# A change to a kernel

A Trainium2 kernel in Tile for eight cores. Each change is traced through the code before it is run; then its result is given, and at the end why.

## The inputs

From the reference program:

~~~python
kernel_name = 'mk_flamingo_gated_d2_seqx_r4_e1defa'
~~~

The reference program's inputs, by name, type and shape, before any split over the cores:

~~~text
x: bfloat16 [8, 256, 512]
ctx_2048: bfloat16 [8, 256, 512]
g_xattn: bfloat16 [2]
g_ffn: bfloat16 [2]
L0_xattn_ssm_kernel: bfloat16 [32, 512]
L0_xattn_D: bfloat16 [32]
L0_ffn_router_w: bfloat16 [8, 512]
L0_ffn_gate_w: bfloat16 [8, 512, 352]
L0_ffn_up_w: bfloat16 [8, 512, 352]
L0_ffn_down_w: bfloat16 [8, 352, 512]
L0_ffn_s_gate_w: bfloat16 [512, 704]
L0_ffn_s_gate_b: bfloat16 [704]
L0_ffn_s_up_w: bfloat16 [512, 704]
L0_ffn_s_up_b: bfloat16 [704]
L0_ffn_s_down_w: bfloat16 [704, 512]
L0_ffn_s_down_b: bfloat16 [512]
L1_xattn_Wq: bfloat16 [512, 512]
L1_xattn_Wg: bfloat16 [512, 512]
L1_xattn_bg: bfloat16 [512]
L1_xattn_Wkv: bfloat16 [1024, 512]
L1_xattn_Wo: bfloat16 [512, 512]
L1_ffn_gamma: bfloat16 [512]
L1_ffn_beta: bfloat16 [512]
L1_ffn_mu: bfloat16 [512, 16, 128]
L1_ffn_scale: bfloat16 [1]
L1_ffn_W1: bfloat16 [16, 512, 128]
L1_ffn_b1: bfloat16 [16, 128]
L1_ffn_W2: bfloat16 [16, 128, 512]
L1_ffn_b2: bfloat16 [16, 512]
~~~

## The kernel

This version passes the check below.

~~~python
import concourse.bass as bass
import concourse.tile as tile
from concourse import mybir
from concourse.masks import make_identity
F = mybir.dt.float32
B = mybir.dt.bfloat16
ACT = mybir.ActivationFunctionType
ALU = mybir.AluOpType
AX = mybir.AxisListType
CORES = ("core_a", "core_b", "hbm")
def input_shard_spec():
    return {"x": (CORES, None, None), "ctx_2048": (CORES, None, None)}
def mk(ap, dims, off=0):
    return bass.AP(ap.tensor, ap.offset + off, [list(ap.ap[0])] + [list(d) for d in dims])
def dram(h, dims, off=0):
    ap = h if isinstance(h, bass.AP) else h[:]
    return bass.AP(ap.tensor, ap.offset + off, [list(d) for d in dims])
def kernel(tc, ins, outs):
    nc = tc.nc
    V, S, G, T, Y = nc.vector, nc.scalar, nc.gpsimd, nc.tensor, nc.sync
    CAP = 96
    PE, SP = mybir.EngineType.PE, mybir.EngineType.SP
    with (
        tc.sbuf_pool(name="cst", bufs=1) as cst,
        tc.sbuf_pool(name="act", bufs=1) as act,
        tc.sbuf_pool(name="wrk", bufs=3) as wrk,
        tc.sbuf_pool(name="big", bufs=1) as big,
        tc.sbuf_pool(name="wexp", bufs=3) as wexp,
        tc.tile_pool(name="ps", bufs=6, space=bass.MemoryType.PSUM) as ps,
        tc.tile_pool(name="pacc", bufs=1, space=bass.MemoryType.PSUM) as pacc,
        tc.tile_pool(name="dr", bufs=1, space=bass.MemoryType.DRAM) as dr,
        tc.manual_schedule(engines={PE, SP}),
    ):
        def psum(shape=(128, 512), dt=F):
            return ps.tile(list(shape), dt, tag="mm", name="mm")
        def load(dst, src):
            Y.dma_start(out=dst, in_=src)
        kp = cst.tile([32, 640], B, name="kp")
        V.memset(kp[:, 0:128], 0.0)
        load(kp[:, 128:640], ins["L0_xattn_ssm_kernel"][:, :])
        dcol = cst.tile([32, 1], B, name="dcol")
        load(dcol[:], dram(ins["L0_xattn_D"], [[1, 32], [1, 1]]))
        xin = act.tile([128, 2, 512], B, name="xin")
        S.dma_start(out=xin[:], in_=ins["x"][0].rearrange("(t p) l -> p t l", p=128))
        cin = act.tile([128, 2, 512], B, name="cin", tag="cin")
        S.dma_start(out=cin[:], in_=ins["ctx_2048"][0].rearrange("(t p) l -> p t l", p=128))
        wkv = act.tile([128, 8, 512], B, name="wkv", tag="wkv")
        load(wkv[:], ins["L1_xattn_Wkv"].rearrange("(o p) d -> p o d", p=128))
        kpd = dr.tile([32, 640], B, name="kpd")
        V.tensor_add(out=kp[:, 128:129], in0=kp[:, 128:129], in1=dcol[:])
        load(kpd[:], kp[:])
        idf = cst.tile([128, 128], F, name="idf")
        make_identity(nc, idf[:])
        idb = cst.tile([128, 128], B, name="idb")
        V.tensor_copy(out=idb[:], in_=idf[:])
        ones = cst.tile([128, 128], B, name="ones")
        V.memset(ones[:], 1.0)
        mhalf = cst.tile([128, 16], F, name="mhalf")
        V.memset(mhalf[:], -0.5)
        tri = cst.tile([128, 128], B, name="tri")
        V.memset(tri[:], 1.0)
        G.affine_select(out=tri[:], in_=tri[:], pattern=[[1, 128]], compare_op=ALU.is_gt, fill=0.0, base=0, channel_multiplier=-1)
        bd = cst.tile([128, 4, 32], F, name="bd")
        V.memset(bd[:], 1.0)
        G.affine_select(out=bd[:], in_=bd[:], pattern=[[-32, 4], [0, 32]], compare_op=ALU.is_ge, fill=0.0, base=0, channel_multiplier=1)
        G.affine_select(out=bd[:], in_=bd[:], pattern=[[32, 4], [0, 32]], compare_op=ALU.is_ge, fill=0.0, base=31, channel_multiplier=-1)
        selc = cst.tile([128, 16, 16], B, name="selc")
        V.memset(selc[:], 1.0)
        G.affine_select(out=selc[:], in_=selc[:], pattern=[[-1, 16], [1, 16]], compare_op=ALU.is_equal, fill=0.0, base=0, channel_multiplier=0)
        io = cst.tile([128, CAP], F, name="io")
        G.iota(io[:], pattern=[[1, CAP]], base=-1000, channel_multiplier=0, allow_small_or_imprecise_dtypes=True)
        TT = []
        for g in range(8):
            t = big.tile([128, 4, 512], B, tag="w4k", name=f"T{g}", bufs=12)
            load(t[:], dram(kpd[:], [[1, 128], [640, 4], [1, 512]], g * 4 * 640 + 1))
            TT.append(t)
        gts = cst.tile([128, 8], B, name="gts")
        load(gts[:, 0:2], dram(ins["g_xattn"], [[0, 128], [1, 2]]))
        load(gts[:, 2:4], dram(ins["g_ffn"], [[0, 128], [1, 2]]))
        load(gts[:, 4:5], dram(ins["L1_ffn_scale"], [[0, 128], [1, 1]]))
        tg = cst.tile([128, 4], F, name="tg")
        S.activation(tg[:], gts[:, 0:4], ACT.Tanh)
        rows = cst.tile([16, 128], B, name="rows")
        V.memset(rows[:], 0.0)
        for j, nm in enumerate(("L0_ffn_s_gate_b", "L0_ffn_s_up_b")):
            for e in range(2):
                r0 = j * 6 + e * 3
                load(rows[r0:r0 + 2, :], dram(ins[nm], [[128, 2], [1, 128]], e * 352))
                load(rows[r0 + 2:r0 + 3, 0:96], dram(ins[nm], [[96, 1], [1, 96]], e * 352 + 256))
        load(rows[12:16, :], dram(ins["L1_xattn_bg"], [[128, 4], [1, 128]]))
        rw = cst.tile([8, 512], B, name="rw")
        load(rw[:], ins["L0_ffn_router_w"][:, :])
        sdb = cst.tile([1, 512], B, name="sdb")
        load(sdb[:], dram(ins["L0_ffn_s_down_b"], [[512, 1], [1, 512]]))
        EW = {}
        def load_expert(e):
            ew = wexp.tile([128, 2, 4, 352], B, name="ew")
            ed = wexp.tile([128, 3, 512], B, name="ed")
            if e < 0:
                c0 = (e + 2) * 352
                gw, uw = (ins[n][:, c0:c0 + 352] for n in ("L0_ffn_s_gate_w", "L0_ffn_s_up_w"))
                dw = ins["L0_ffn_s_down_w"][c0:c0 + 352, :]
            else:
                gw, uw, dw = (ins[n][e] for n in ("L0_ffn_gate_w", "L0_ffn_up_w", "L0_ffn_down_w"))
            load(ew[:, 0], gw.rearrange("(k p) i -> p k i", p=128))
            load(ew[:, 1], uw.rearrange("(k p) i -> p k i", p=128))
            load(ed[:, 0:2, :], dw[0:256, :].rearrange("(k p) d -> p k d", p=128))
            load(ed[0:96, 2, :], dw[256:352, :])
            EW[e] = (ew, ed)
        load_expert(-2)
        load_expert(-1)
        load_expert(0)
        def ln_stats(src):
            st = wrk.tile([128, 6], F, name="st")
            V.bn_stats(st[:], src)
            mv = wrk.tile([128, 2], F, name="mv")
            V.bn_aggr(mv[:], st[:])
            rstd = wrk.tile([128, 1], F, name="rstd")
            V.tensor_scalar_add(out=rstd[:], in0=mv[:, 1:2], scalar1=1e-5)
            G.tensor_tensor(out=rstd[:], in0=rstd[:], in1=mhalf[:, 0:1], op=ALU.pow)
            return mv, rstd
        def wtrans(wt, src, o0, kk):
            pw = psum((128, 2, 512), B)
            for k2 in range(2):
                k = kk * 2 + k2
                for o in range(4):
                    T.transpose(pw[:, k2, o * 128:(o + 1) * 128], src[:, o0 + o, k * 128:(k + 1) * 128], idb[:])
            S.copy(out=wt[:, kk * 2:kk * 2 + 2, :], in_=pw[:])
        def phi(pin, out, n):
            mn = wrk.tile([128, n], F, name="mn", tag="f512", bufs=4)
            V.tensor_scalar_min(out=mn[:], in0=pin, scalar1=0.0)
            ex = wrk.tile([128, n], F, name="ex", tag="f512", bufs=4)
            S.activation(ex[:], mn[:], ACT.Exp)
            V.scalar_tensor_tensor(out=out, in0=pin, scalar=0.0, in1=ex[:], op0=ALU.max, op1=ALU.add)
        qx = act.tile([128, 32, 4, 16], F, name="qx", tag="q8")
        qn = act.tile([128, 2, 512], F, name="xf", tag="xf")
        for t in range(2):
            mv, rstd = ln_stats(xin[:, t, :])
            V.tensor_scalar(qn[:, t, :], xin[:, t, :], mv[:, 0:1], rstd[:], ALU.subtract, ALU.mult)
        crev = act.tile([128, 2, 4, 128], B, name="crev", tag="kf")
        for t in range(2):
            V.tensor_copy(out=crev[:, t], in_=mk(cin[:, t], [[128, 4], [-1, 128]], 127))
        cT_ = act.tile([128, 4, 256], B, name="ctxT")
        kx = act.tile([128, 32, 4, 16], B, name="kx", tag="kx")
        P = act.tile([128, 32, 4, 52], B, name="P", tag="p13")
        Z = act.tile([128, 4, 8, 256], B, name="Z", tag="z16")
        x1 = act.tile([128, 2, 512], F, name="x1", tag="x1")
        pk = psum((128, 4, 256), B)
        for t in range(2):
            for lb in range(4):
                T.transpose(pk[:, lb, t * 128:(t + 1) * 128], crev[:, t, lb, :], idb[:])
        pkv = pk[:].rearrange("p b (h i) -> p h b i", i=8)
        for hh in range(2):
            hs = slice(hh * 16, hh * 16 + 16)
            (V.tensor_copy if hh == 0 else S.copy)(out=kx[:, hs, :, 3:11], in_=pkv[:, hs])
            V.tensor_copy(out=kx[:, hs, :, 11:15], in_=kx[:, hs, :, 3:7])
            V.tensor_copy(out=kx[:, hs, :, 0:3], in_=kx[:, hs, :, 8:11])
        for t in range(2):
            pq = psum((128, 4, 128), F)
            for lb in range(4):
                T.transpose(pq[:, lb, :], qn[:, t, lb * 128:(lb + 1) * 128], idf[:])
            hs = slice(t * 16, t * 16 + 16)
            S.copy(out=qx[:, hs, :, 3:11], in_=pq[:].rearrange("p b (h i) -> p h b i", i=8))
            G.tensor_copy(out=qx[:, hs, :, 11:15], in_=qx[:, hs, :, 3:7])
            G.tensor_copy(out=qx[:, hs, :, 0:3], in_=qx[:, hs, :, 8:11])
        pc_ = psum((128, 4, 256), B)
        for lb in range(4):
            for t in range(2):
                T.transpose(pc_[:, lb, t * 128:(t + 1) * 128], cin[:, t, lb * 128:(lb + 1) * 128], idb[:])
        S.copy(out=cT_[:], in_=pc_[:])
        def products(g):
            e = G if g in (2, 4, 6) else V
            kv = kx[:, g * 4:g * 4 + 4]
            pp = P[:, g * 4:g * 4 + 4]
            e.tensor_mul(out=mk(pp, [[52, 16], [1, 8]]), in0=mk(kv, [[16, 16], [1, 8]], 3), in1=mk(kv, [[16, 16], [1, 8]], 3))
            e.tensor_mul(
                out=mk(pp, [[52, 16], [11, 4], [1, 11]], 8),
                in0=mk(kv, [[16, 16], [0, 4], [1, 11]]),
                in1=mk(kv, [[16, 16], [1, 4], [1, 11]], 1),
            )
        def conv(h0):
            py = psum((128, 416))
            for j in range(2):
                hd = h0 + j
                for d in range(4):
                    T.matmul(
                        py[:, j * 208 + d * 52:(j + 1) * 208],
                        lhsT=TT[hd // 4][:, hd % 4, d * 128:(d + 1) * 128],
                        rhs=mk(P[:, hd], [[1, (4 - d) * 52]]),
                        start=(d == 0), stop=(d == 3),
                    )
            V.tensor_mul(
                out=mk(Z[:], [[8, 2], [2048, 4], [256, 5], [1, 8]], h0 * 8),
                in0=mk(py[:], [[208, 2], [52, 4], [11, 5], [1, 8]]),
                in1=mk(qx[:, h0:h0 + 2], [[64, 2], [16, 4], [1, 5], [1, 8]], 3),
            )
            V.tensor_mul(
                out=mk(Z[:], [[8, 2], [2048, 4], [256, 3], [1, 8]], 5 * 256 + h0 * 8),
                in0=mk(py[:], [[208, 2], [52, 4], [10, 3], [1, 8]], 10),
                in1=mk(qx[:, h0:h0 + 2], [[64, 2], [16, 4], [-1, 3], [1, 8]], 2),
            )
        def reduce_(t):
            po = pacc.tile([128, 512], F, name=f"acc{t}", tag=f"acc{t}")
            for lb in range(4):
                for d in range(8):
                    T.matmul(po[:, lb * 128:(lb + 1) * 128], lhsT=Z[:, lb, d, t * 128:(t + 1) * 128], rhs=idb[:], start=(d == 0), stop=(d == 7))
            V.scalar_tensor_tensor(out=x1[:, t, :], in0=po[:], scalar=tg[:, 0:1], in1=xin[:, t, :], op0=ALU.mult, op1=ALU.add)
        xnT = act.tile([128, 4, 256], B, name="xnT", tag="xnT")
        xnTf = act.tile([128, 4, 256], F, name="xnTf", tag="xnTf")
        xnf = act.tile([128, 2, 512], F, name="xf", tag="xf")
        xnb = act.tile([128, 2, 512], B, name="xnb")
        def ln_moe(t):
            mv, rstd = ln_stats(x1[:, t, :])
            V.tensor_scalar(xnf[:, t, :], x1[:, t, :], mv[:, 0:1], rstd[:], ALU.subtract, ALU.mult)
            G.tensor_copy(out=xnb[:, t, :], in_=xnf[:, t, :])
        def ln_moe_T(t):
            px = psum((128, 4, 128))
            for k in range(4):
                T.transpose(px[:, k, :], xnf[:, t, k * 128:(k + 1) * 128], idf[:])
            S.copy(out=xnT[:, :, t * 128:(t + 1) * 128], in_=px[:])
            V.tensor_copy(out=xnTf[:, :, t * 128:(t + 1) * 128], in_=px[:])
        wkT = act.tile([128, 4, 512], B, name="wkT", tag="wT0")
        wvT = act.tile([128, 4, 512], B, name="wvT", tag="wT1")
        products(0)
        products(1)
        for g in range(8):
            if g + 2 < 8:
                products(g + 2)
            conv(g * 4)
            conv(g * 4 + 2)
            if g < 4:
                wtrans((wkT, wvT)[g // 2], wkv, (g // 2) * 4, g % 2)
            if g == 4:
                reduce_(0)
                ln_moe(0)
            if g == 6:
                ln_moe_T(0)
        pv = psum((128, 16), B)
        T.transpose(pv[:], rows[:], idb[0:16, 0:16])
        cols = cst.tile([128, 16], F, name="cols")
        S.copy(out=cols[:], in_=pv[:])
        bgh = cst.tile([128, 4], F, name="bgh")
        G.tensor_scalar_mul(out=bgh[:], in0=cols[:, 12:16], scalar1=0.5)
        prw = psum((128, 4, 8), B)
        for k in range(4):
            T.transpose(prw[:, k, :], rw[:, k * 128:(k + 1) * 128], idb[0:8, 0:8])
        rwT = cst.tile([128, 4, 8], F, name="rwT")
        S.copy(out=rwT[:], in_=prw[:])
        reduce_(1)
        ln_moe(1)
        kf = act.tile([128, 2, 512], B, name="kf", tag="kf")
        vf = act.tile([128, 2, 512], B, name="vf", tag="vf")
        for t in range(2):
            pkk = psum()
            pvv = psum()
            for lb in range(4):
                T.matmul(pkk[:], lhsT=cT_[:, lb, t * 128:(t + 1) * 128], rhs=wkT[:, lb, :], start=(lb == 0), stop=(lb == 3))
            for lb in range(4):
                T.matmul(pvv[:], lhsT=cT_[:, lb, t * 128:(t + 1) * 128], rhs=wvT[:, lb, :], start=(lb == 0), stop=(lb == 3))
            phi(pkk[:], kf[:, t, :], 512)
            S.copy(out=vf[:, t, :], in_=pvv[:])
        ln_moe_T(1)
        acc = [pacc.tile([128, 512], F, name=f"acc{t}", tag=f"acc{t}") for t in range(2)]
        for t in range(2):
            T.matmul(acc[t][:], lhsT=ones[0:1, :], rhs=sdb[:], start=True, stop=False)
        def shared_up(e):
            ew, _ = EW[e]
            hh = wrk.tile([128, 3, 256], B, name="hh", bufs=2)
            for it in range(3):
                n = 128 if it < 2 else 96
                pg = psum((128, 2, 256))
                for w in range(2):
                    for k in range(4):
                        T.matmul(pg[0:n, w, :], lhsT=ew[:, w, k, it * 128:it * 128 + n], rhs=xnT[:, k, :], start=(k == 0), stop=(k == 3))
                sl = wrk.tile([128, 256], B, name="sl")
                ci = (e + 2) * 3 + it
                S.activation(sl[0:n], pg[0:n, 0, :], ACT.Silu, bias=cols[0:n, ci:ci + 1])
                V.scalar_tensor_tensor(out=hh[0:n, it, :], in0=pg[0:n, 1, :], scalar=cols[0:n, 6 + ci:7 + ci], in1=sl[0:n], op0=ALU.add, op1=ALU.mult)
            return hh
        def shared_down(e, hh):
            _, ed = EW[e]
            for it in range(3):
                n = 128 if it < 2 else 96
                for t in range(2):
                    T.matmul(acc[t][:], lhsT=hh[0:n, it, t * 128:(t + 1) * 128], rhs=ed[0:n, it, :], start=False, stop=False)
        pl = psum((128, 2, 8))
        for t in range(2):
            for k in range(4):
                T.matmul(pl[:, t, :], lhsT=xnTf[:, k, t * 128:(t + 1) * 128], rhs=rwT[:, k, :], start=(k == 0), stop=(k == 3))
        lg = cst.tile([128, 2, 8], F, name="lg")
        V.tensor_copy(out=lg[:], in_=pl[:])
        m8 = cst.tile([128, 2, 8], F, name="m8")
        for t in range(2):
            V.max(m8[:, t, :], lg[:, t, :])
        mk2 = cst.tile([128, 2, 8], B, name="mk2")
        V.tensor_tensor(out=mk2[:], in0=lg[:], in1=mk(m8[:], [[8, 2], [0, 8]], 1), op=ALU.is_ge)
        hs0 = shared_up(-2)
        ppos = psum((128, 2, 8))
        T.matmul(ppos[:, 0, :], lhsT=tri[:], rhs=mk2[:, 0, :], start=True, stop=True)
        T.matmul(ppos[:, 1, :], lhsT=ones[:], rhs=mk2[:, 0, :], start=True, stop=False)
        T.matmul(ppos[:, 1, :], lhsT=tri[:], rhs=mk2[:, 1, :], start=False, stop=True)
        sv = cst.tile([128, 2, 8], F, name="sv")
        V.scalar_tensor_tensor(out=sv[:], in0=mk2[:], scalar=-1000.0, in1=ppos[:], op0=ALU.mult, op1=ALU.add)
        GG = act.tile([128, 2, 2, 8, CAP], B, name="GG", tag="z16")
        for t in range(2):
            V.tensor_tensor(out=GG[:, 0, t], in0=mk(io[:], [[0, 8], [1, CAP]]), in1=mk(sv[:, t], [[1, 8], [0, CAP]]), op=ALU.is_equal)
        dl = cst.tile([128, 2], F, name="dl")
        V.tensor_sub(out=dl[:], in0=m8[:, :, 0], in1=m8[:, :, 1])
        th = cst.tile([128, 2], F, name="th")
        S.activation(th[:], dl[:], ACT.Tanh, scale=0.5)
        c2 = cst.tile([128, 2], F, name="c2")
        V.tensor_scalar(c2[:], th[:], -0.5, 0.5, ALU.mult, ALU.add)
        cw = cst.tile([128, 2, 8], F, name="cw")
        ca = cst.tile([128, 2, 8], F, name="ca")
        V.tensor_tensor(out=ca[:], in0=lg[:], in1=mk(m8[:], [[8, 2], [0, 8]]), op=ALU.is_ge)
        V.tensor_mul(out=ca[:], in0=ca[:], in1=mk(th[:], [[1, 2], [0, 8]]))
        V.tensor_mul(out=cw[:], in0=mk2[:], in1=mk(c2[:], [[1, 2], [0, 8]]))
        V.tensor_add(out=cw[:], in0=cw[:], in1=ca[:])
        for t in range(2):
            G.tensor_mul(out=GG[:, 1, t], in0=GG[:, 0, t], in1=mk(cw[:, t], [[1, 8], [0, CAP]]))
        hs1 = shared_up(-1)
        shared_down(-2, hs0)
        load_expert(1)
        shared_down(-1, hs1)
        load_expert(2)
        xg = act.tile([128, 4, 8, CAP], B, name="xg", tag="p13")
        for half in range(2):
            for k in range(4):
                pgt = psum((128, 4, CAP))
                for t in range(2):
                    T.matmul(pgt[:], lhsT=xnb[:, t, k * 128:(k + 1) * 128], rhs=GG[:, 0, t, half * 4:half * 4 + 4, :], start=(t == 0), stop=(t == 1))
                (S.copy if k % 2 else V.tensor_copy)(out=xg[:, k, half * 4:half * 4 + 4, :], in_=pgt[:])
        Sbd = act.tile([128, 4, 128], B, name="Sbd")
        Kbd = act.tile([128, 4, 128], B, name="Kbd")
        p1 = psum((128, 4, 128))
        p2 = psum((128, 4, 128))
        for o in range(4):
            for t in range(2):
                T.matmul(p1[:, o, :], lhsT=kf[:, t, o * 128:(o + 1) * 128], rhs=vf[:, t, o * 128:(o + 1) * 128], start=(t == 0), stop=(t == 1))
            for t in range(2):
                T.matmul(p2[:, o, :], lhsT=kf[:, t, o * 128:(o + 1) * 128], rhs=ones[:], start=(t == 0), stop=(t == 1))
        bdv = mk(bd[:], [[0, 4], [1, 128]])
        V.scalar_tensor_tensor(out=Sbd[:], in0=p1[:], scalar=0.5, in1=bdv, op0=ALU.mult, op1=ALU.mult)
        V.tensor_mul(out=Kbd[:], in0=p2[:], in1=bdv)
        ST = act.tile([128, 8, 256], B, name="ST", tag="xf")
        for e4 in range(2):
            pst = psum((128, 4, 256), B)
            for j in range(4):
                for t in range(2):
                    T.transpose(pst[0:CAP, j, t * 128:(t + 1) * 128], GG[:, 1, t, e4 * 4 + j, :], idb[:])
            S.copy(out=ST[0:CAP, e4 * 4:e4 * 4 + 4, :], in_=pst[0:CAP])
        def ex_up(e):
            ew, _ = EW[e]
            pg = psum((128, 3, CAP))
            pu = psum((128, 3, CAP))
            for w, pp in ((0, pg), (1, pu)):
                for it in range(3):
                    n = 128 if it < 2 else 96
                    for k in range(4):
                        T.matmul(pp[0:n, it, :], lhsT=ew[:, w, k, it * 128:it * 128 + n], rhs=xg[:, k, e, :], start=(k == 0), stop=(k == 3))
            sl = wrk.tile([128, 3, CAP], B, name="sle", tag="sle", bufs=2)
            hh = wrk.tile([128, 3, CAP], B, name="hhe", tag="hhe", bufs=2)
            S.activation(sl[:, 0:2], pg[:, 0:2], ACT.Silu)
            S.activation(sl[0:96, 2], pg[0:96, 2], ACT.Silu)
            V.tensor_mul(out=hh[:, 0:2], in0=pu[:, 0:2], in1=sl[:, 0:2])
            V.tensor_mul(out=hh[0:96, 2], in0=pu[0:96, 2], in1=sl[0:96, 2])
            return hh
        def ex_down(e, hh):
            _, ed = EW[e]
            py = psum()
            for it in range(3):
                n = 128 if it < 2 else 96
                T.matmul(py[0:CAP], lhsT=hh[0:n, it, :], rhs=ed[0:n, it, :], start=(it == 0), stop=(it == 2))
            ye = wrk.tile([128, 512], B, name="ye", bufs=2)
            (S.copy if e % 2 else V.tensor_copy)(out=ye[0:CAP], in_=py[0:CAP])
            return ye
        def ex_scatter(e, ye):
            for t in range(2):
                T.matmul(acc[t][:], lhsT=ST[0:CAP, e, t * 128:(t + 1) * 128], rhs=ye[0:CAP], start=False, stop=(e == 7))
        wqT = act.tile([128, 4, 512], B, name="wqT", tag="wT0")
        wgT = act.tile([128, 4, 512], B, name="wgT", tag="wT1")
        woT = act.tile([128, 4, 512], B, name="woT", tag="wT2")
        hprev = ex_up(0)
        yprev = None
        for e in range(8):
            if e + 3 < 8:
                load_expert(e + 3)
            if e == 0:
                wqg = act.tile([128, 8, 512], B, name="wkv", tag="wkv")
                load(wqg[:, 0:4, :], ins["L1_xattn_Wq"].rearrange("(o p) d -> p o d", p=128))
                load(wqg[:, 4:8, :], ins["L1_xattn_Wg"].rearrange("(o p) d -> p o d", p=128))
            if e == 2:
                wo_ = act.tile([128, 4, 512], B, name="wo_", tag="kx")
                load(wo_[:], ins["L1_xattn_Wo"].rearrange("(o p) d -> p o d", p=128))
            hnext = ex_up(e + 1) if e < 7 else None
            y = ex_down(e, hprev)
            if e in (1, 2):
                wtrans(wqT, wqg, 0, e - 1)
            if e in (3, 4):
                wtrans(wgT, wqg, 4, e - 3)
            if e in (5, 6):
                wtrans(woT, wo_, 0, e - 5)
            if yprev is not None:
                ex_scatter(e - 1, yprev)
            yprev, hprev = y, hnext
        ex_scatter(7, yprev)
        x2 = act.tile([128, 2, 512], F, name="x2")
        for t in range(2):
            V.scalar_tensor_tensor(out=x2[:, t, :], in0=acc[t][:], scalar=tg[:, 2:3], in1=x1[:, t, :], op0=ALU.mult, op1=ALU.add)
        mu, w1, w2 = [], [], []
        musrc = ins["L1_ffn_mu"].rearrange("(p k) e s -> p k (e s)", k=4)
        for k in range(4):
            t = big.tile([128, 2048], B, tag="w4k", name=f"mu{k}", bufs=12)
            load(t[:], musrc[:, k, :])
            mu.append(t)
        gam = cst.tile([128, 512], B, name="gam")
        load(gam[:], dram(ins["L1_ffn_gamma"], [[0, 128], [1, 512]]))
        bet = cst.tile([128, 512], B, name="bet")
        load(bet[:], dram(ins["L1_ffn_beta"], [[0, 128], [1, 512]]))
        b1r = cst.tile([1, 2048], B, name="b1r")
        load(b1r[:], dram(ins["L1_ffn_b1"], [[2048, 1], [1, 2048]]))
        b2t = cst.tile([16, 512], B, name="b2t")
        load(b2t[:], ins["L1_ffn_b2"][:, :])
        for g in range(4):
            t = big.tile([128, 4, 4, 128], B, tag="w4k", name=f"w1{g}", bufs=12)
            load(t[:], ins["L1_ffn_W1"][g * 4:g * 4 + 4].rearrange("e (p k) h -> p e k h", k=4))
            w1.append(t)
        for g in range(4):
            t = big.tile([128, 4, 512], B, tag="w4k", name=f"w2{g}", bufs=12)
            load(t[:], ins["L1_ffn_W2"][g * 4:g * 4 + 4].rearrange("e h d -> h e d"))
            w2.append(t)
        def ln_T(xs):
            xT = act.tile([128, 4, 256], B, name="xnT", tag="xnT")
            for t in range(2):
                mv, rstd = ln_stats(xs[:, t, :])
                xb = wrk.tile([128, 512], B, name="xb", bufs=2)
                V.tensor_scalar(xb[:], xs[:, t, :], mv[:, 0:1], rstd[:], ALU.subtract, ALU.mult)
                px = psum((128, 4, 128), B)
                for k in range(4):
                    T.transpose(px[:, k, :], xb[:, k * 128:(k + 1) * 128], idb[:])
                S.copy(out=xT[:, :, t * 128:(t + 1) * 128], in_=px[:])
            return xT
        xcT = ln_T(x2)
        qT = act.tile([128, 4, 256], B, name="qT", tag="kf")
        agT = act.tile([128, 4, 256], B, name="agT", tag="vf")
        thts = []
        for o2 in range(2):
            pq = psum((128, 2, 256))
            pg = psum((128, 2, 256))
            for j in range(2):
                o = o2 * 2 + j
                for k in range(4):
                    T.matmul(pq[:, j, :], lhsT=wqT[:, k, o * 128:(o + 1) * 128], rhs=xcT[:, k, :], start=(k == 0), stop=(k == 3))
            phi(mk(pq[:], [[1, 512]]), mk(qT[:, o2 * 2:o2 * 2 + 2, :], [[1, 512]]), 512)
            for j in range(2):
                o = o2 * 2 + j
                for k in range(4):
                    T.matmul(pg[:, j, :], lhsT=wgT[:, k, o * 128:(o + 1) * 128], rhs=xcT[:, k, :], start=(k == 0), stop=(k == 3))
            tht = wrk.tile([128, 2, 256], F, name="tht", tag="tht", bufs=2)
            for j in range(2):
                S.activation(tht[:, j, :], pg[:, j, :], ACT.Tanh, bias=bgh[:, o2 * 2 + j:o2 * 2 + j + 1], scale=0.5)
            thts.append(tht)
        for o2 in range(2):
            pn = psum((128, 2, 256))
            pd = psum((128, 2, 256))
            for j in range(2):
                o = o2 * 2 + j
                T.matmul(pn[:, j, :], lhsT=Sbd[:, o, :], rhs=qT[:, o, :], start=True, stop=True)
                T.matmul(pd[:, j, :], lhsT=Kbd[:, o, :], rhs=qT[:, o, :], start=True, stop=True)
            rd = wrk.tile([128, 2, 256], F, name="rd", tag="f512", bufs=4)
            V.tensor_scalar_add(out=rd[:], in0=pd[:], scalar1=1e-6)
            V.reciprocal(rd[:], rd[:])
            ng = wrk.tile([128, 2, 256], F, name="ng", tag="f512", bufs=4)
            V.scalar_tensor_tensor(out=ng[:], in0=thts[o2][:], scalar=1.0, in1=pn[:], op0=ALU.add, op1=ALU.mult)
            V.tensor_mul(out=agT[:, o2 * 2:o2 * 2 + 2, :], in0=ng[:], in1=rd[:])
        x3 = act.tile([128, 2, 512], F, name="x3", tag="x1")
        mqa = act.tile([128, 2, 2048], B, name="mqa", tag="q8")
        mqb = act.tile([128, 2048], B, name="mqb", tag="xf")
        mqc = act.tile([128, 2048], B, name="mqc", tag="kx")
        mqs = [mqa[:, 0], mqa[:, 1], mqb[:], mqc[:]]
        pcs = psum((128, 4, 16))
        for k in range(4):
            if k % 2 == 0:
                V.tensor_mul(out=mqs[k], in0=mu[k][:], in1=mu[k][:])
            else:
                S.activation(mqs[k], mu[k][:], ACT.Square)
        for t in range(2):
            po = pacc.tile([128, 512], F, name=f"acc{t}", tag=f"acc{t}")
            for o in range(4):
                T.matmul(po[:], lhsT=agT[:, o, t * 128:(t + 1) * 128], rhs=woT[:, o, :], start=(o == 0), stop=(o == 3))
            V.scalar_tensor_tensor(out=x3[:, t, :], in0=po[:], scalar=tg[:, 1:2], in1=x2[:, t, :], op0=ALU.mult, op1=ALU.add)
        for k in range(4):
            for e in range(16):
                T.matmul(pcs[:, k, e:e + 1], lhsT=mqs[k][:, e * 128:(e + 1) * 128], rhs=ones[:, 0:1], start=True, stop=True)
        xhT = act.tile([128, 4, 256], B, name="xnT", tag="xnT")
        nrm = act.tile([128, 2], F, name="nrm")
        for t in range(2):
            mv, rstd = ln_stats(x3[:, t, :])
            xl = wrk.tile([128, 512], F, name="xl", tag="f512", bufs=4)
            V.tensor_scalar(xl[:], x3[:, t, :], mv[:, 0:1], rstd[:], ALU.subtract, ALU.mult)
            V.tensor_mul(out=xl[:], in0=xl[:], in1=gam[:])
            V.tensor_add(out=xl[:], in0=xl[:], in1=bet[:])
            sq = wrk.tile([128, 512], F, name="sq", tag="f512", bufs=4)
            ss = wrk.tile([128, 1], F, name="ss")
            S.activation(sq[:], xl[:], ACT.Square, accum_out=ss[:])
            rn = wrk.tile([128, 1], F, name="rn")
            V.tensor_scalar_max(out=ss[:], in0=ss[:], scalar1=1e-24)
            G.tensor_tensor(out=rn[:], in0=ss[:], in1=mhalf[:, 0:1], op=ALU.pow)
            V.tensor_mul(out=nrm[:, t:t + 1], in0=rn[:], in1=ss[:])
            xb = wrk.tile([128, 4, 128], B, name="xb", bufs=2)
            V.tensor_scalar_mul(out=xb[:], in0=xl[:].rearrange("p (q k) -> p k q", k=4), scalar1=rn[:])
            px = psum((128, 4, 128), B)
            for k in range(4):
                T.transpose(px[:, k, :], xb[:, k, :], idb[:])
            S.copy(out=xhT[:, :, t * 128:(t + 1) * 128], in_=px[:])
        ssq = cst.tile([128, 16], F, name="ssq")
        V.tensor_reduce(ssq[:], pcs[:].rearrange("p k e -> p e k"), AX.X, ALU.add)
        cs = cst.tile([128, 16], F, name="cs")
        V.tensor_scalar_max(out=ssq[:], in0=ssq[:], scalar1=1e-24)
        G.tensor_tensor(out=cs[:], in0=ssq[:], in1=mhalf[:], op=ALU.pow)
        scl = cst.tile([128, 1], F, name="scl")
        V.tensor_copy(out=scl[:], in_=gts[:, 4:5])
        V.tensor_scalar_mul(out=cs[:], in0=cs[:], scalar1=scl[:])
        LT = act.tile([128, 16, 256], B, name="LT", tag="p13")
        DD = act.tile([128, 2, 4096], B, name="DD", tag="z16")
        DT = DD[:, 0, :].rearrange("p (e n) -> p e n", n=256)
        Dn = DD[:, 1, :].rearrange("p (t n) -> p t n", t=2)
        xw = act.tile([128, 2, 2048], B, name="xw", tag="q8")
        mx = act.tile([128, 16], F, name="mx")
        nmx = act.tile([128, 16], F, name="nmx")
        sm = act.tile([128, 16], F, name="sm")
        rs = act.tile([128, 16], F, name="rs")
        for g in range(8):
            pl = psum((128, 2, 256))
            for j in range(2):
                e = g * 2 + j
                for k in range(4):
                    T.matmul(pl[:, j, :], lhsT=mu[k][:, e * 128:(e + 1) * 128], rhs=xhT[:, k, :], start=(k == 0), stop=(k == 3))
            for j in range(2):
                e = g * 2 + j
                V.tensor_scalar(LT[:, e, :], pl[:, j, :], cs[:, e:e + 1], None, ALU.mult, ALU.max, accum_out=mx[:, e:e + 1])
            G.tensor_scalar_mul(out=nmx[:, g * 2:g * 2 + 2], in0=mx[:, g * 2:g * 2 + 2], scalar1=-1.0)
            for j in range(2):
                e = g * 2 + j
                S.activation(DT[:, e, :], LT[:, e, :], ACT.Exp, bias=nmx[:, e:e + 1], accum_out=sm[:, e:e + 1])
        for t in range(2):
            for g in range(4):
                pw = psum()
                for k in range(4):
                    T.matmul(pw[:], lhsT=xhT[:, k, t * 128:(t + 1) * 128], rhs=w1[g][:, :, k, :], start=(k == 0), stop=(k == 3))
                if t == 0:
                    V.tensor_scalar_mul(out=xw[:, t, g * 512:(g + 1) * 512], in0=pw[:], scalar1=nrm[:, t:t + 1])
                else:
                    S.activation(xw[:, t, g * 512:(g + 1) * 512], pw[:], ACT.Copy, scale=nrm[:, t:t + 1])
        mt = act.tile([128, 8, 256], B, name="mt", tag="kx")
        V.tensor_max(out=mt[:], in0=LT[:, 0:8, :], in1=LT[:, 8:16, :])
        V.tensor_max(out=mt[:, 0:4, :], in0=mt[:, 0:4, :], in1=mt[:, 4:8, :])
        V.tensor_max(out=mt[:, 0:2, :], in0=mt[:, 0:2, :], in1=mt[:, 2:4, :])
        V.tensor_max(out=mt[:, 0, :], in0=mt[:, 0, :], in1=mt[:, 1, :])
        mn_ = act.tile([128, 2], B, name="mn_")
        mb = act.tile([128, 256], B, name="mb")
        CT = act.tile([128, 16, 256], B, name="CT", tag="wkv")
        def disp(g):
            V.reciprocal(rs[:, g * 4:g * 4 + 4], sm[:, g * 4:g * 4 + 4])
            pd = psum((128, 2, 512), B)
            for j in range(4):
                e = g * 4 + j
                V.tensor_scalar_mul(out=DT[:, e, :], in0=DT[:, e, :], scalar1=rs[:, e:e + 1])
                for t in range(2):
                    T.transpose(pd[:, t, j * 128:(j + 1) * 128], DT[:, e, t * 128:(t + 1) * 128], idb[:])
            S.copy(out=Dn[:, :, g * 512:(g + 1) * 512], in_=pd[:])
        he = act.tile([128, 16, 128], B, name="he", tag="xnTf")
        def hidden(g):
            ph = psum((128, 4, 128))
            T.matmul(ph[:], lhsT=ones[0:1, :], rhs=b1r[:, g * 512:(g + 1) * 512], start=True, stop=False)
            for j in range(4):
                e = g * 4 + j
                for t in range(2):
                    T.matmul(ph[:, j, :], lhsT=Dn[:, t, e * 128:(e + 1) * 128], rhs=xw[:, t, e * 128:(e + 1) * 128], start=False, stop=(t == 1 and j == 3))
            S.activation(he[:, g * 4:g * 4 + 4, :], ph[:], ACT.Gelu)
        disp(0)
        disp(1)
        pm = psum((128, 2, 128), B)
        for t in range(2):
            T.transpose(pm[:, t, :], mt[:, 0, t * 128:(t + 1) * 128], idb[:])
        V.tensor_reduce(mn_[:], pm[:], AX.X, ALU.max)
        disp(2)
        pmb = psum((128, 256))
        for t in range(2):
            T.matmul(pmb[:, t * 128:(t + 1) * 128], lhsT=mk(mn_[:], [[0, 128]], t), rhs=idb[:], start=True, stop=True)
        V.tensor_copy(out=mb[:], in_=pmb[:])
        disp(3)
        for g in range(4):
            V.tensor_sub(out=LT[:, g * 4:g * 4 + 4, :], in0=LT[:, g * 4:g * 4 + 4, :], in1=mk(mb[:], [[0, 4], [1, 256]]))
            S.activation(CT[:, g * 4:g * 4 + 4, :], LT[:, g * 4:g * 4 + 4, :], ACT.Exp)
        for g in range(4):
            hidden(g)
        pcn = psum((16, 256))
        for e in range(16):
            T.matmul(pcn[:], lhsT=selc[:, e, :], rhs=CT[:, e, :], start=(e == 0), stop=(e == 15))
        csT = act.tile([16, 256], B, name="csT")
        V.tensor_copy(out=csT[:], in_=pcn[:])
        gT = act.tile([128, 16, 256], B, name="gT", tag="p13")
        for g in range(8):
            pg = psum((128, 2, 256))
            for j in range(2):
                e = g * 2 + j
                T.matmul(pg[:, j, :], lhsT=he[:, e, :], rhs=CT[:, e, :], start=True, stop=True)
            (V.tensor_copy if g % 2 else S.copy)(out=gT[:, g * 2:g * 2 + 2, :], in_=pg[:])
        pz = psum((128, 2))
        for t in range(2):
            T.matmul(pz[:, t:t + 1], lhsT=csT[:, t * 128:(t + 1) * 128], rhs=ones[0:16, 0:1], start=True, stop=True)
        rz = act.tile([128, 2], F, name="rz")
        V.reciprocal(rz[:], pz[:])
        V.tensor_scalar_mul(out=rz[:], in0=rz[:], scalar1=tg[:, 3:4])
        mine = act.tile([128, 2, 512], B, name="mine", tag="cin")
        for t in range(2):
            po = pacc.tile([128, 512], F, name=f"acc{t}", tag=f"acc{t}")
            T.matmul(po[:], lhsT=csT[:, t * 128:(t + 1) * 128], rhs=b2t[:], start=True, stop=False)
            for e in range(16):
                T.matmul(po[:], lhsT=gT[:, e, t * 128:(t + 1) * 128], rhs=w2[e // 4][:, e % 4, :], start=False, stop=(e == 15))
            V.scalar_tensor_tensor(out=mine[:, t, :], in0=po[:], scalar=rz[:, t:t + 1], in1=x3[:, t, :], op0=ALU.mult, op1=ALU.add)
        every = act.tile([128, 8, 1024], B, name="every", tag="z16")
        with tc.collective(replica_groups=[list(range(8))], shared_outs=[every[:]], sems=1) as cc:
            (recv,) = cc.sems
            cc.remote_dma_broadcast_einops(every[:], mine[:].rearrange("p t l -> p (t l)"), remote_sem=recv, repeat="R p f -> S p R f")
            cc.wait_inc(recv, 16, acquire=[every[:]])
        for r in range(8):
            Y.dma_start(out=outs[0][r].rearrange("(t p) l -> p t l", p=128), in_=every[:, r, :].rearrange("p (t l) -> p t l", t=2))
~~~

## The check

Each version is built for the chip and then run in the instruction-level simulator with its race detector on. The run must end, and the outputs must be finite and agree with the reference within bounds. A version can fail by a data race, a semaphore race, a deadlock, NaN or inf, wrong values, a read of memory that it has not written, or a refusal by the build. The simulator fills memory that was never written with NaN and refuses most reads of bytes that still belong to an earlier tile. Tile gives a tile its slot at its first write; tiles of one tag take their slots in the order in which the code first writes them, while other ready work may be reordered; a deadlock over slots is found when the kernel is built.

## Change 1, to the kernel above

~~~diff
--- before.py
+++ after.py
@@ -2,6 +2,7 @@
 import concourse.tile as tile
 from concourse import mybir
 from concourse.masks import make_identity
+from concourse.replica_groups import get_cc_xor_peer_info
 F = mybir.dt.float32
 B = mybir.dt.bfloat16
 ACT = mybir.ActivationFunctionType
@@ -613,17 +614,30 @@
         rz = act.tile([128, 2], F, name="rz")
         V.reciprocal(rz[:], pz[:])
         V.tensor_scalar_mul(out=rz[:], in0=rz[:], scalar1=tg[:, 3:4])
-        mine = act.tile([128, 2, 512], B, name="mine", tag="cin")
-        for t in range(2):
-            po = pacc.tile([128, 512], F, name=f"acc{t}", tag=f"acc{t}")
-            T.matmul(po[:], lhsT=csT[:, t * 128:(t + 1) * 128], rhs=b2t[:], start=True, stop=False)
-            for e in range(16):
-                T.matmul(po[:], lhsT=gT[:, e, t * 128:(t + 1) * 128], rhs=w2[e // 4][:, e % 4, :], start=False, stop=(e == 15))
-            V.scalar_tensor_tensor(out=mine[:, t, :], in0=po[:], scalar=rz[:, t:t + 1], in1=x3[:, t, :], op0=ALU.mult, op1=ALU.add)
-        every = act.tile([128, 8, 1024], B, name="every", tag="z16")
-        with tc.collective(replica_groups=[list(range(8))], shared_outs=[every[:]], sems=1) as cc:
-            (recv,) = cc.sems
-            cc.remote_dma_broadcast_einops(every[:], mine[:].rearrange("p t l -> p (t l)"), remote_sem=recv, repeat="R p f -> S p R f")
-            cc.wait_inc(recv, 16, acquire=[every[:]])
-        for r in range(8):
-            Y.dma_start(out=outs[0][r].rearrange("(t p) l -> p t l", p=128), in_=every[:, r, :].rearrange("p (t l) -> p t l", t=2))
+        NP = 4
+        mine = [act.tile([128, 256], B, name=f"mine{p}") for p in range(NP)]
+        evs = act.tile([128, NP, 7, 256], B, name="every", tag="z16")
+        with tc.collective(replica_groups=[list(range(8))], shared_outs=[evs[:]], sems=NP) as cc:
+            for p in range(NP):
+                t, h = p // 2, p % 2
+                cl = slice(h * 256, h * 256 + 256)
+                po = pacc.tile([128, 512], F, name=f"acc{h}", tag=f"acc{h}")
+                T.matmul(po[:, 0:256], lhsT=csT[:, t * 128:(t + 1) * 128], rhs=b2t[:, cl], start=True, stop=False)
+                for e in range(16):
+                    T.matmul(po[:, 0:256], lhsT=gT[:, e, t * 128:(t + 1) * 128], rhs=w2[e // 4][:, e % 4, cl], start=False, stop=(e == 15))
+                V.scalar_tensor_tensor(out=mine[p][:], in0=po[:, 0:256], scalar=rz[:, t:t + 1], in1=x3[:, t, cl], op0=ALU.mult, op1=ALU.add)
+            for arm in tc.SwitchCoreId([mybir.EngineType.Pool, SP]):
+                r = arm.logical % 8
+                if r:
+                    to = get_cc_xor_peer_info(arm.logical, r, node_id_4=arm.node_id_4)
+                    for p in range(NP):
+                        cc.remote_dma(evs[:, p, r - 1, :], mine[p][:], remote_sem=cc.sems[p], pid=to.peer_pid, routing_id=to.peer_routing_id, dma_engine_mask=to.peer_dma_mask)
+                else:
+                    cc.wait_entry_barrier(synchronizes=[evs[:]])
+                    n = sum(get_cc_xor_peer_info(arm.logical + k, k, node_id_4=arm.node_id_4).peer_dma_mask.bit_count() for k in range(1, 8))
+                    for p in range(NP):
+                        t, h = p // 2, p % 2
+                        ov = outs[0].rearrange("r (t p) l -> p r t l", p=128)[:, :, t, h * 256:h * 256 + 256]
+                        cc.wait_inc(cc.sems[p], n, acquire=[evs[:, p]])
+                        Y.dma_start(out=ov[:, 0, :], in_=mine[p][:])
+                        Y.dma_start(out=ov[:, 1:8, :], in_=evs[:, p])
~~~

### Trace

1. The diff, in order.
   - The import adds `get_cc_xor_peer_info`.
   - `mine` changes from one [128,2,512] bf16 tile of tag `cin` to four [128,256] bf16 tiles named `mine0`..`mine3`, in `act` (bufs=1).
   - `every` [128,8,1024] becomes `evs` [128,4,7,256], still tag `z16`.
   - The collective takes four semaphores, and the final matmuls move inside it. There are four passes over `acc0`/`acc1`, each 256 columns wide.
   - The broadcast becomes `tc.SwitchCoreId([Pool, SP])`: seven arms (r = 1..7) send, and the r = 0 arm waits and stores.
   - The eight output stores become eight stores on the r = 0 core only: four of `mine[p]` and four of `evs[:, p]`.

2. Space. The `mine` tiles take 4 × 512 = 2048 bytes per partition. `cin` keeps its 2048-byte slot because its first tile still uses it, so the growth is 2048 bytes. `evs` is 4·7·256·2 = 14336 bytes. The `z16` slot is sized by Z at 4·8·256·2 = 16384, so `evs` fits. Is there 2 KiB of room? Adding up the pools:
   - `act`: xin 2048, cin 2048, wkv 8192, q8 8192 (qx 32·4·16·4), xf 4096, kf 2048, ctxT 2048, kx 4096, p13 13312, z16 16384, x1 4096, xnT 2048, xnTf 4096, xnb 2048, wT0–wT2 12288, vf 2048, Sbd 1024, Kbd 1024, x2 4096, csT 512, mb 512, and small tiles near 300. Running sums: 2048+2048+8192+8192 = 20480; +4096+2048+2048+4096 = 32768; +13312+16384 = 62464; +4096+2048+4096+2048 = 74752; +12288+2048+2048 = 91136; +4096+1024+300 ≈ 96556.
   - `big`: 12 × 4096 = 49152.
   - `wexp`: 3 × (5632 + 3072) = 26112.
   - `wrk`: f512 8192, hh 3072, sl 1536, sle and hhe 2304, ye 2048, xb 2048, tht 4096, small ones about 200; about 23500.
   - `cst`: kp 1280, idf 512, idb 256, ones 256, tri 256, bd 512, selc 512, io 384, rows 256, rw 1024, sdb 1024, gam 1024, bet 1024, b1r 4096, b2t 1024, small ones near 900; about 14340.
   
   The total is near 209700 bytes. The usable figure is about 208 KiB, which leaves about 3.1 KB before the 2048, so the sum needs refining with padding.

3. The Trainium skill's SBUF page gives 224 KiB active less a 16 KiB descriptor carveout, about 208 KiB. A byte sum for `act`, with 32-byte rounding:
   - large tiles: 91136 + 4096 (x2) = 95232, in which Sbd and Kbd (2048 together) were the last 2048 and vf was the one before. csT 512 and mb 512 bring 96256.
   - nrm 32, mx, nmx, sm, rs 64 each, mn_ 32, rz 32: 352. `act` = 96608.
   
   `wrk`: 8192 + 3072 + 1536 + 1152·... sle is 3·96·2 = 576, ×2 = 1152; hhe 1152; ye 2·1024 = 2048; xb 2·1024 = 2048; tht 2·2048 = 4096; st, mv, rstd, ss, rn at 32 × 3 each = 480. The sum is 8192+3072+1536+2304+2048+2048+4096+480 = 23776.
   
   `cst`: the listed large ones are 1280+512+256+256+256+512+512+384+256+1024+1024+1024+1024+4096+1024 = 13440. Small ones: dcol 32, mhalf 64, gts 32, tg 32, cols 64, bgh 32, rwT 128, lg 64, m8 64, mk2 32, sv 64, dl 32, th 32, c2 32, cw 64, ca 64, ssq 64, cs 64, scl 32: 992. `cst` = 14432.
   
   Total before: 96608 + 49152 + 26112 + 23776 + 14432 = 210080. After: 212128. The limit is about 212,800, leaving about 700 bytes. It fits on this sum, narrowly. `make_identity`'s own scratch, if it has any, is not printed.

4. PSUM. `mm` has six slots of one bank each and `acc0`/`acc1` one each: eight banks. `po` remains [128,512] F, one bank. Pass 0 uses acc0, pass 1 acc1, pass 2 acc0 again, which must wait for the read of `po` in pass 0. The vector read precedes that in program order and Tile adds the wait. The release depends only on the STT, which waits on nothing later, so no slot cycle arises. `start=True` covers 0:256 and the read covers 0:256.

5. Indices. p = 0..3 gives (t,h) = (0,0),(0,1),(1,0),(1,1). `w2[e // 4][:, e % 4, cl]` is [128,256], `b2t[:, cl]` is [16,256], and `csT[:, t*128:...]` is [16,128]. `x3[:, t, cl]` is [128,256]. All match the 256-column output, and `rz[:, t:t+1]` is unchanged.

6. Output coverage. `outs[0].rearrange("r (t p) l -> p r t l")[:, :, t, cl]` is [128, 8, 256]. `ov[:, 0, :]` is [128,256] from `mine[p]`, and `ov[:, 1:8, :]` is [128,7,256] from `evs[:, p]`. Over four p this fills every row r = 0..7. Only the core with `arm.logical % 8 == 0` writes. Is that enough for the check? Previously every core wrote all eight rows into its own `outs`. If each core's output is compared, cores 1..7 leave theirs unwritten. The printed code has `input_shard_spec` and no output spec, so whether the output is read from one core is not shown. The deliberate rank-0 gather suggests a single copy is read, yet no printed line settles it.

7. Row mapping. The sender with r writes `evs[:, p, r - 1, :]`, which the receiver stores to row r. In the old version the source rank R sat at index R. Does r map to logical rank? `r = arm.logical % 8` and the replica group is 0..7, so yes. XOR peer: r ^ r = 0, so each sender targets rank 0. Row order holds.

8. Semaphore count. The receiver sums `peer_dma_mask.bit_count()` for k = 1..7 with `arm.logical + k` and XOR k; each sender uses `get_cc_xor_peer_info(arm.logical, r)`, the same arguments apart from the base. For sender logical = base + r, these are identical calls, provided `node_id_4` agrees. Each sender's transfer p increments `cc.sems[p]` by its number of masked engines, so n is the total. Each p has its own semaphore, so a later piece cannot fill an earlier wait. That closes the mixing of counts of the kind the DMA page warns about.

9. Is the send ordered after `mine[p]` is written? `cc.remote_dma` reads `mine[p][:]`, a tile tracked by Tile, inside a Switch block scheduled as a unit. The Pool arm waits for the vector STT of all four pieces it reads. The sends are on Pool and the stores on SP, both listed for SwitchCoreId. `cc.wait_inc` carries no engine argument here, and which engine takes it is not shown.

10. Landing in `evs` before the receiver's old tile is done? Its slot `z16` last held DD, read through `Dn` in `hidden` and `DT`. `shared_outs=[evs[:]]` declares the landing zone at collective entry; senders need the receiver's readiness. The r = 0 arm calls `cc.wait_entry_barrier(synchronizes=[evs[:]])`, while the sender arms call none explicitly. Does `remote_dma` wait by itself? The old code also gave `remote_dma_broadcast_einops` no explicit barrier, so sends carry the entry wait themselves, and the explicit call stands on the core that sends nothing. That is consistent with a builder that requires the barrier to be consumed on every arm.

11. PE and SP are under `manual_schedule`, so they keep program order. The matmuls precede the SP arm in code. SP's stores at r = 0 wait for remote data, and nothing on PE waits for SP afterwards. No cycle is visible. Stores of `evs[:, p]` follow `wait_inc` with `acquire=[evs[:, p]]`, so the four slices are covered individually.

12. DMA legality. The remote sources are [128,256] bf16 rows of 512 bytes with matching destination rows, partitions in dim 0. No transposing DMA runs, so the transpose-with-remote-write hang has no partner. The stores are plain, uncast bf16, and PSUM is not touched by DMA.

13. Weighing. No fault follows from the printed lines. The riskiest access is the remote write into `evs`, whose slot held DD; `shared_outs=[evs[:]]` with the entry wait that the sends carry closes it. The remaining doubts are about 700 bytes of SBUF and the rank-0-only output. The forecast is a pass.

Verdict before the run: it passes the check (chance of passing: 69 in 100).

### Result

The version passed the check.

## Why change 1 passed

A near version read memory that it had not written, or went out of bounds:

~~~text
concourse.bass_interp.WorkerFailure: Worker process crashed during simulation: 2 (exit code 1), 4 (exit code 1), 5 (exit code 1), 6 (exit code 1), 7 (exit code 1)
Worker 2 raised RuntimeError: Attempt to read data for sbuf tensor every_1944 (id: 217) accessed memory that's potentially conflicting with
- DD_1590 (line 526, id: 202)
(The other workers' errors are in this exception's `raised`, and on stderr.)
~~~

From that version to this one:

~~~diff
--- before.py
+++ after.py
@@ -615,28 +615,29 @@
         V.reciprocal(rz[:], pz[:])
         V.tensor_scalar_mul(out=rz[:], in0=rz[:], scalar1=tg[:, 3:4])
-        mine = act.tile([128, 2, 512], B, name="mine", tag="cin")
-        every = act.tile([128, 8, 2, 512], B, name="every", tag="z16")
-        with tc.collective(replica_groups=[list(range(8))], shared_outs=[every[:]], sems=4) as cc:
-            for t in range(2):
-                po = [pacc.tile([128, 512], F, name=f"acc{h}", tag=f"acc{h}") for h in range(2)]
-                for h in range(2):
-                    cl = slice(h * 256, h * 256 + 256)
-                    T.matmul(po[h][:, 0:256], lhsT=csT[:, t * 128:(t + 1) * 128], rhs=b2t[:, cl], start=True, stop=False)
-                    for e in range(16):
-                        T.matmul(po[h][:, 0:256], lhsT=gT[:, e, t * 128:(t + 1) * 128], rhs=w2[e // 4][:, e % 4, cl], start=False, stop=(e == 15))
-                    V.scalar_tensor_tensor(out=mine[:, t, cl], in0=po[h][:, 0:256], scalar=rz[:, t:t + 1], in1=x3[:, t, cl], op0=ALU.mult, op1=ALU.add)
-                if t == 1:
-                    V.tensor_copy(out=every[:, 0, :, :], in_=mine[:])
-            for arm in tc.SwitchCoreId([mybir.EngineType.Pool]):
+        NP = 4
+        mine = [act.tile([128, 256], B, name=f"mine{p}") for p in range(NP)]
+        evs = act.tile([128, NP, 7, 256], B, name="every", tag="z16")
+        with tc.collective(replica_groups=[list(range(8))], shared_outs=[evs[:]], sems=NP) as cc:
+            for p in range(NP):
+                t, h = p // 2, p % 2
+                cl = slice(h * 256, h * 256 + 256)
+                po = pacc.tile([128, 512], F, name=f"acc{h}", tag=f"acc{h}")
+                T.matmul(po[:, 0:256], lhsT=csT[:, t * 128:(t + 1) * 128], rhs=b2t[:, cl], start=True, stop=False)
+                for e in range(16):
+                    T.matmul(po[:, 0:256], lhsT=gT[:, e, t * 128:(t + 1) * 128], rhs=w2[e // 4][:, e % 4, cl], start=False, stop=(e == 15))
+                V.scalar_tensor_tensor(out=mine[p][:], in0=po[:, 0:256], scalar=rz[:, t:t + 1], in1=x3[:, t, cl], op0=ALU.mult, op1=ALU.add)
+            for arm in tc.SwitchCoreId([mybir.EngineType.Pool, SP]):
                 r = arm.logical % 8
                 if r:
                     to = get_cc_xor_peer_info(arm.logical, r, node_id_4=arm.node_id_4)
-                    for t in range(2):
-                        cc.remote_dma(every[:, r, t, :], mine[:, t, :], remote_sem=cc.sems[t], pid=to.peer_pid, routing_id=to.peer_routing_id, dma_engine_mask=to.peer_dma_mask)
+                    for p in range(NP):
+                        cc.remote_dma(evs[:, p, r - 1, :], mine[p][:], remote_sem=cc.sems[p], pid=to.peer_pid, routing_id=to.peer_routing_id, dma_engine_mask=to.peer_dma_mask)
                 else:
-                    cc.wait_entry_barrier(synchronizes=[every[:]])
+                    cc.wait_entry_barrier(synchronizes=[evs[:]])
                     n = sum(get_cc_xor_peer_info(arm.logical + k, k, node_id_4=arm.node_id_4).peer_dma_mask.bit_count() for k in range(1, 8))
-                    for t in range(2):
-                        cc.wait_inc(cc.sems[t], n, acquire=[every[:, :, t, :]])
-        for t in range(2):
-            Y.dma_start(out=outs[0].rearrange("r (t p) l -> p r t l", p=128)[:, :, t, :], in_=every[:, :, t, :])
+                    for p in range(NP):
+                        t, h = p // 2, p % 2
+                        ov = outs[0].rearrange("r (t p) l -> p r t l", p=128)[:, :, t, h * 256:h * 256 + 256]
+                        cc.wait_inc(cc.sems[p], n, acquire=[evs[:, p]])
+                        Y.dma_start(out=ov[:, 0, :], in_=mine[p][:])
+                        Y.dma_start(out=ov[:, 1:8, :], in_=evs[:, p])
~~~

The easiest place to break is a read of the `z16` tile on a core that receives nothing. Every sender targets the r = 0 core: seven arms call `cc.remote_dma`, and only that core's buffer is filled.

The near version wrote row 0 locally with `V.tensor_copy(out=every[:, 0, :, :], in_=mine[:])`, then stored `in_=every[:, :, t, :]` after the switch, on every core. On cores 1 to 7, rows 1..7 were never written there, and those bytes still belonged to `DD`, the slot's previous tile. The message names exactly that pair, `every_1944` against `DD_1590`, in worker 2. That the other listed workers failed the same way is likely.

Here both stores sit in the `else` arm, and r = 0's own piece goes straight from `mine[p]`, so a sending core never reads `evs`.

On r = 0 the order holds through `cc.wait_inc(cc.sems[p], n, acquire=[evs[:, p]])`. It executes nothing itself; the later read of `evs[:, p]` waits for the count. Each p has its own semaphore, and `n` adds the mask bits of the same seven peer calls that the senders make. The deciding rule, no read of bytes still held by an earlier tile, is the check's and appears in the message. No chip run is shown.

The trace in hindsight. The forecast was right, but the trace reached it partly beside the real risk. Step 6 sees that only the r = 0 core stores, then asks only about output coverage, not that a store elsewhere would read an unfilled `evs`. Step 13 names the incoming write as riskiest instead.

No false statement was found; the SBUF sum recounts to 210080, then 212128, leaving about 700 bytes.

The pass settles for this check that the space suffices and that cores 1..7 need not store. Step 10's claim that sends carry the entry wait was inference from the old code. Step 9's open point closes: `wait_inc` runs on no engine by default, and later accesses of its `acquire=` buffers wait for the count.

To carry over. When an all-core broadcast becomes a gather to one core, check that every later read of the receive buffer runs only on the core that receives, and that it names the buffer given in `acquire=`.
